# A change to a kernel

A Trainium2 kernel in raw Bass. Each change is traced through the code before it is run; then its result is given, and at the end why.

## The inputs

From the reference program:

~~~python
kernel_name = 'mk_perceiver_d1_seqx_r2_0635d6'
~~~

The reference program's inputs, by name, type and shape:

~~~text
x: float32 [32, 32, 1024]
ctx_512: float32 [32, 257, 256]
L0_xattn_Wq: float32 [1024, 1024]
L0_xattn_Wkv_expand: float32 [2048, 256]
L0_xattn_Wout: float32 [1024, 1024]
L0_attn_nu_log: float32 [128]
L0_attn_theta_log: float32 [128]
L0_attn_B_re: float32 [128, 1024]
L0_attn_B_im: float32 [128, 1024]
L0_attn_C_re: float32 [1024, 128]
L0_attn_C_im: float32 [1024, 128]
L0_attn_D: float32 [1024]
L0_ffn_in_gamma: float32 [1024]
L0_ffn_in_beta: float32 [1024]
L0_ffn_agg_w: float32 [1024, 1024]
L0_ffn_agg_b: float32 [1024]
L0_ffn_pn_gamma: float32 [1024]
L0_ffn_pn_beta: float32 [1024]
L0_ffn_d1_w: float32 [1024, 4096]
L0_ffn_d1_b: float32 [4096]
L0_ffn_d2_w: float32 [4096, 1024]
L0_ffn_d2_b: float32 [1024]
L0_ffn_bc_w: float32 [1024, 1024]
L0_ffn_bc_b: float32 [1024]
L0_ffn_gate_w: float32 [1024, 1024]
L0_ffn_gate_b: float32 [1024]
L0_ffn_out_gamma: float32 [1024]
L0_ffn_out_beta: float32 [1024]
~~~

## The kernel

This version passes the check below. Parts that the changes do not touch are left out, as marked.

~~~python
from contextlib import ExitStack
import concourse.bass as bass
from concourse import mybir
F32 = mybir.dt.float32
I32 = mybir.dt.int32
ALU = mybir.AluOpType
ACT = mybir.ActivationFunctionType
AX = mybir.AxisListType
P = 128
BANK = 512
TWO_PI = 6.283185307179586
MASKED = -1.0e38
# ... lines 13 to 17 left out
    def one(self, instruction, by=1):
# ... lines 19 to 26 left out
def build(nc, x, xT, ctxT_d, wkT_d, wvT_d, wqT_d, woT_d, bT_d, cT_d, nu_log, theta_log, Dskip,
          in_gamma, in_beta, agg_w, agg_b, pn_gamma, pn_beta, d1_w, d1_b, d2_w, d2_b,
          bc_w, bc_b, gate_w, gate_b, out_gamma, out_beta, out):
    NB, SQ, D = x.shape
    L = 256
    HEADS = 16
    HD = D // HEADS
    KD, KL = D // P, L // P
    BT = P // SQ
    G = NB // BT
    TG = G // 2
# ... lines 38 to 43 left out
    assert SQ == 32 and P == NST and L == 2 * P and W4 == 256 and H4 == 2 * BANK and TG * P == BANK
    x_t = x.rearrange("b s d -> (b s) d").rearrange("(g p) d -> g p d", p=P)
    out_t = out.rearrange("b s d -> (b s) d").rearrange("(g p) d -> g p d", p=P)
    with ExitStack() as ctx:
        mem = ctx.enter_context(nc.sbuf_tensor("mem", [P, 53200], F32))
# ... lines 49 to 61 left out
        R_O = R_WKV + KL * 2 * D
        R_WO = R_O + G * D
        R_BC = R_WO + KD * D
# ... lines 65 to 69 left out
        oT = shaped(take(G * D, R_O), g=G, k=KD, t=P)
        xcT = [shaped(take(KD * BANK, R_WO + g * KD * BANK), k=KD, t=BANK) for g in range(2)]
        woT = shaped(take(KD * D, R_WO), k=KD, n=D)
        ctxT = [shaped(take(KL * BANK, R_BC + 2 * D + g * KL * BANK), k=KL, t=BANK) for g in range(2)]
        bT = shaped(take(2 * D, R_BC), c=2, k=KD, n=NST)
        cT = shaped(take(2 * D, R_BC + 2 * D), c=2, n=D)
        gw = shaped(take(KD * D, R_WQ), k=KD, n=D)
        kT = shaped(take(4 * D, R_T), c=KD, t=BANK)
        v = shaped(take(4 * D, R_T + 4 * D), t=TG, n=D)
        R_U = R_T + 8 * D
        top[0] = R_U
        qT = shaped(take(4 * D), c=KD, t=BANK)
        soft = [shaped(take(HEADS * SQ), h=HEADS, k=SQ) for _ in range(2)]
        probsT = shaped(take(HEADS * P), h=HEADS, q=P)
        QUAD, TOK = KD // 2, 2 * P
# ... lines 85 to 89 left out
        lo, hi = slice(0, QUAD), slice(QUAD, KD)
        early, late = slice(0, TOK), slice(TOK, BANK)
        x_sum = [[shaped(take(D, R_U + (4 + i) * D), k=QUAD, t=TOK) for i in range(3)],
# ... lines 93 to 97 left out
        x1 = take(D, R_U + 4 * D)
        x1n = take(D, R_U + 5 * D)
# ... lines 100 to 103 left out
        stmp = shaped(take(2 * P), c=2, b=BT, t=SQ)
        R_H = top[0]
        hT = shaped(take(2 * P), c=2, b=BT, t=SQ)
        R_SKIP = top[0]
        dskip = take(D)
        diag = shaped(take(BANK, R_SKIP), t=TG, n=P)
        q_first, q_u2, q_u3 = take(TOK, R_H - TOK), take(TOK, R_H), take(TOK, R_SKIP + BANK)
        soft.append(shaped(take(HEADS * SQ, R_SKIP), h=HEADS, k=SQ))
# ... lines 112 to 122 left out
        last_product = shaped(take(BANK, R_T + D), w=2, m=2 * BT, t=SQ)
        th_old = take(W4, R_T + D + BANK)
        last_weight = shaped(take(2 * SQ, R_T + D + BANK + W4), w=2, t=SQ)
        h_last = shaped(take(2 * NB, R_T + D + BANK + W4 + 2 * SQ), c=2, b=NB)
        last_sum = shaped(take(4 * BT, R_T + D + BANK + W4 + 2 * SQ + 2 * NB), w=2, c=2, b=BT)
        row_pick = take(2 * NB - BT, R_T + D + BANK + W4 + 2 * SQ + 2 * NB + 4 * BT)
# ... lines 129 to 141 left out
        causal = take(SQ)
# ... lines 143 to 149 left out
        rs8 = take(G)
# ... lines 151 to 187 left out
        x2_d = nc.dram_tensor("x2_spill", [G, P, D], F32, kind="Internal").ap()
        gate_d = nc.dram_tensor("gate_spill", [G, P, D], F32, kind="Internal").ap()
        def bank(i, cols=BANK):
            return ps[:, i * BANK:i * BANK + cols]
        TA, TB = bank(0), bank(1)
# ... lines 193 to 209 left out
        wo_in = sem("wo_in")
        b_in, c_in = sem("b_in"), sem("c_in")
        c_negated = sem("c_negated")
        state_zero = sem("state_zero")
        mean_diag, mean_full, xc_ready = sem("mean_diag"), sem("mean_full"), sem("xc_ready")
        v8_ready, rs_ready = sem("v8_ready"), sem("rs_ready")
        proj_full, proj_evac = sem("proj_full"), sem("proj_evac")
        wq_sums, x_sums = sem("wq_sums"), sem("x_sums")
        q_full, q_read = sem("q_full"), sem("q_read")
# ... lines 219 to 221 left out
        dskip_loaded = sem("dskip_loaded")
# ... lines 223 to 226 left out
        o_full, o_evac = sem("o_full"), sem("o_evac")
        s_full, s_read = sem("s_full"), sem("s_read")
        shifted_ready = sem("shifted_ready")
        exp_ready = sem("exp_ready")
        pT_ready = sem("pT_ready")
        y_full, y_read = sem("y_full"), sem("y_read")
        x1n_ready = sem("x1n_ready")
# ... lines 234 to 267 left out
        passed_dve, passed_pe = sem("passed_dve"), sem("passed_pe")
        out_done = sem("out_done")
        block = ctx.enter_context(nc.Block())
        K0, V0, K1, V1, PROJ = 0, KD, 2 * KD, 3 * KD, 4 * KD
        NP = KD // 2
        P1, P6, P7, P5, P2, P4, P3 = range(1, 8)
        U2, U3, C22, U4, C11, C21, C12 = range(1, 8)
        Q_END = 7 * 2 * NP
# ... lines 276 to 282 stand in the diff
        OLD = G - 2
        FIRST = [8, 42, 66, 96, 123]
        GAPS = [(2, 0, 1)] + [(2, 2, 1)] * (STEPS - 1)
        HID_A, HID_B = 11, 18
        def gates_after(step, q):
            first = FIRST[step] + sum(GAPS[step])
            return first + (q + 1) * (FIRST[step + 1] - first) // PIECES
        def half_done(step, q):
# ... lines 291 to 300 left out
        def _(sp):
            sp.dma_start(ctxT[0], ctxT_d[0]).then_inc(ctx_in[0], 16)
            sp.dma_start(x_all[:, 0:TG, :], x_t[0:TG].rearrange("g p d -> p g d")).then_inc(xs_in[0], 16)
# ... lines 304 to 307 left out
            sp.dma_start(x_all[:, TG:G, :], x_t[TG:G].rearrange("g p d -> p g d")).then_inc(xs_in[1], 16)
# ... lines 309 to 312 left out
            for name, w in (("in_g", in_gamma), ("in_b", in_beta), ("agg_b", agg_b), ("pn_g", pn_gamma),
                            ("pn_b", pn_beta), ("d2_b", d2_b), ("bc_b", bc_b)):
                for j in range(NJ):
                    sp.dma_start(packed[name][32 * j:32 * j + 32, :],
                                 w[None, j * W4:(j + 1) * W4].broadcast_to([32, W4])).then_inc(par_loaded, 16)
            sp.wait_ge(q_full, Q_END)
            sp.dma_start(woT, woT_d).then_inc(wo_in, 16)
            sp.dma_start(bT, bT_d).then_inc(b_in, 16)
            sp.dma_start(gw, gate_w).then_inc(gw_loaded, 16)
            sp.wait_ge(proj_full, PROJ)
            sp.dma_start(cT, cT_d).then_inc(c_in, 16)
            def load_resident(r, signal):
# ... lines 325 to 332 stand in the diff
            sp.dma_start(shaped(ring[0], j=2, n=D), agg_w[0]).then_inc(slot_in[0], 16)
            def store_x2(g):
                sp.wait_ge(c_read, 2 * g + 3)
                sp.dma_start(x2_d[g, :, :], x2).then_inc(x2_stored, 16)
            def next_x(g):
# ... lines 338 to 343 stand in the diff
            for i in range(1, G // 2):
                next_x(2 * i)
                store_x2(2 * i - 2)
                next_x(2 * i + 1)
                store_x2(2 * i - 1)
                sp.wait_ge(y_full, 4 * i)
                load_resident(1 + i, res_o)
            sp.wait_ge(y_full, 2 * G)
# ... lines 352 to 357 left out
            for j in range(NJ):
                sp.dma_start(d1_bias[32 * j:32 * j + 32, :],
                             d1_b[None, j * H4:(j + 1) * H4].broadcast_to([32, H4])).then_inc(dbias_loaded, 16)
# ... lines 361 to 389 left out
            sp.dma_start(t_gamma, out_gamma[None, :].broadcast_to([P, D])).then_inc(tail_in, 16)
            sp.dma_start(t_beta, out_beta[None, :].broadcast_to([P, D])).then_inc(tail_in, 16)
# ... lines 392 to 409 left out
        def _(pool):
# ... lines 411 to 420 left out
            quad = shaped(probsT[:, 0, :], j=BT, k=SQ)
            then(nc.gpsimd.memset(quad, 0.0))
            then(nc.gpsimd.affine_select(out=quad, in_=quad, compare_op=ALU.is_ge, fill=MASKED, base=0,
                                         pattern=[[-SQ, BT], [-1, SQ]], channel_multiplier=1))
# ... lines 425 to 434 left out
            for g in range(2):
                tiles = slice(g * TG, (g + 1) * TG)
                pool.wait_ge(v8_ready, g + 1)
                power_of(rs8[:, tiles], veps8[:, tiles], power8[:, tiles]).then_inc(rs_ready, 1)
# ... lines 439 to 445 left out
            pool.wait_ge(q_full, 7 * NP)
# ... lines 447 to 449 left out
            def residual(g, xd=xd):
                pool.wait_ge(var_ready, g + 1)
                power_of(rstd, veps, power).then_inc(rstd_ready, 1)
                if xd is not xd_last and g:
                    pool.wait_ge(c_read, 2 * g + 1)
                pool.wait_ge(x1n_ready, g + 1)
                nc.gpsimd.tensor_tensor(xd, x1n, dskip, ALU.mult).then_inc(xd_half, 1)
                pool.wait_ge(xd_half, g + 1)
                nc.gpsimd.tensor_tensor(xd, xd, x1, ALU.add).then_inc(xd_ready, 1)
            pool.wait_ge(s_full, G)
# ... lines 460 to 462 left out
            ones_where_zero(row_pick[:, NB - BT:NB], 1 - SQ, [[-SQ, BT]]).then_inc(pick_ready, 1)
            pool.wait_ge(dskip_loaded, 16)
            for g in range(G - 1):
                residual(g)
            pool.wait_ge(zv_ready, 1)
            power_of(zscale[:, 0:OLD], vz[:, 0:OLD], powers8[:, 0:OLD]).then_inc(zr_ready, 1)
            residual(G - 1, xd_last)
# ... lines 470 to 480 left out
            for j in range(NJ):
                then(ones_where_zero(spread.rearrange("p g (q s) -> p g q s", q=BT), -32 * j,
                                     [[-BT, G], [-1, BT], [0, SQ]], 0.5))
# ... lines 484 to 492 left out
        def _(act):
# ... lines 494 to 503 left out
            def projected(p, dst):
                act.wait_ge(proj_full, p + 1)
                copy(dst, bank(p % 3)).then_inc(proj_evac, 1)
            def keys(p):
                if p == K1:
                    act.wait_ge(s_full, TG)
                projected(p, kT[:, p % KD, :])
            def values(p):
                if p == V1:
                    act.wait_ge(o_full, 2 * TG)
                t, n = divmod(p % KD, 2)
                projected(p, v[:, t, n * BANK:(n + 1) * BANK])
            def first_product(p):
                act.wait_ge(q_full, 7 * p + P1)
                if p:
                    act.wait_ge(q_read, 7 * (p - 1) + C11)
                copy(q_first, q_bank(p, P1)).then_inc(first_copied, 1)
            def exponentials(t):
# ... lines 522 to 528 stand in the diff
                    copy(oT[:, t, :, 64 * n:64 * n + 64], shaped(bank(4 + n), k=KD, t=64)).then_inc(o_evac, 1)
            for p in range(K0, V0):
                keys(p)
            for p in range(V0, K1):
                values(p)
            first_product(0)
            act.wait_ge(ssm_in, 32)
            nc.scalar.activation(ssm[:, 2:4], ssm[:, 0:2], ACT.Exp).then_inc(ssm_act, 1)
            first_product(1)
            first_product(2)
            act.wait_ge(ssm_arg, 1)
            nc.scalar.activation(ssm[:, 7:8], ssm[:, 4:5], ACT.Exp)
            nc.scalar.activation(ssm[:, 8:9], ssm[:, 5:6], ACT.Sin)
            nc.scalar.activation(ssm[:, 9:10], ssm[:, 5:6], ACT.Sin, scale=0.5).then_inc(ssm_act, 1)
            nc.scalar.activation(scratch, ssm[:, 0:1], ACT.Exp)
            first_product(3)
# ... lines 545 to 556 stand in the diff
            for p in range(K1, V1):
# ... lines 558 to 575 stand in the diff
                for c in range(2):
                    last = nc.scalar.activation(state[0][:, c, :, 16:16 + SQ],
                                                shaped(bank(6)[:, c * P:(c + 1) * P], b=BT, t=SQ),
                                                ACT.Copy, scale=gam)
                last.then_inc(bu_evac, 1)
            act.wait_ge(gam_ready, 1)
            act.wait_ge(const_ready, 2)
            act.sem_inc(bu_evac, 1)
# ... lines 584 to 586 left out
            last = x2_d.rearrange("g (b s) d -> (g b) s d", s=SQ)
            act.wait_ge(pick_ready, 1)
            act.wait_ge(x2_stored, 16 * OLD)
            for j in range(NJ):
                act.dma_start(th_old[32 * j:32 * j + OLD * BT, :], last[0:OLD * BT, SQ - 1, j * W4:(j + 1) * W4])\
# ... lines 592 to 595 left out
            def z_norm(t):
                act.wait_ge(zx_loaded, 16 * t + 16)
                act.wait_ge(zshift_ready, 1 if t < OLD else 2)
                nc.scalar.activation(zst, zst, ACT.Identity, scale=zscale[:, t:t + 1], bias=zshift[:, t:t + 1])\
                    .then_inc(z_ready, 1)
            def tanh(t, tile):
                act.wait_ge(g_read, 2 * t + 4)
                nc.scalar.activation(tile, tile, ACT.Tanh, scale=0.5).then_inc(tanh_ready, 1)
# ... lines 604 to 622 left out
            act.wait_ge(y_read, 2 * G)
# ... lines 624 to 648 left out
            nc.scalar.activation(t_gamma, t_gamma, ACT.Copy, scale=float(D) ** 0.5).then_inc(gamma_ready, 1)
# ... lines 650 to 658 left out
        def _(dve):
# ... lines 660 to 668 left out
            def norm(dst, src, n):
                dve.wait_ge(rstd_ready, n + 1)
                return nc.vector.tensor_scalar(dst, src, mv[:, 0:1], rstd, ALU.subtract, ALU.mult)
# ... lines 672 to 705 left out
            def tile_stats(t):
                if t % TG == 0:
                    dve.wait_ge(xs_in[t // TG], 16)
# ... lines 709 to 713 left out
            def mean_diagonals(g):
                tiles = slice(g * TG, (g + 1) * TG)
                ts(veps8[:, tiles], mv8[:, tiles, 1], LN_EPS, float(HD), ALU.add, ALU.mult).then_inc(v8_ready, 1)
                if g:
                    dve.wait_ge(mean_full, g)
                for t in range(TG):
                    last = ts(diag[:, t, :], ident, mv8[:, g * TG + t, 0:1], None, ALU.mult)
                last.then_inc(mean_diag, 1)
            def centre(g, ks):
                dve.wait_ge(mean_full, g + 1)
                dve.wait_ge(xT_in[g], 16)
                for k in ks:
                    tt(xcT[g][:, k, :], xcT[g][:, k, :], bank((3, 6)[g]), ALU.subtract).then_inc(xc_ready, 1)
# ... lines 727 to 737 left out
            def x_t1(g):
                dve.wait_ge(xc_ready, KD * (g + 1))
                if g:
                    dve.wait_ge(q_full, 7 * (NP - 1) + P1)
                tt(x_sum[g][0], xcT[g][:, lo, late], xcT[g][:, lo, early], ALU.subtract).then_inc(x_sums, 1)
            def x_t2(g):
                dve.wait_ge(x_sums, 4 * g + 1)
                if g:
                    dve.wait_ge(q_full, 7 * (NP - 1) + P7)
# ... lines 747 to 749 left out
            def x_t4(g):
                dve.wait_ge(x_sums, 4 * g + 2)
                if g:
                    dve.wait_ge(q_full, 7 * (NP - 1) + P2)
                tt(x_sum[g][2], xcT[g][:, hi, early], x_sum[g][1], ALU.subtract).then_inc(x_sums, 1)
            def u2(p):
                dve.wait_ge(first_copied, p + 1)
                dve.wait_ge(q_full, 7 * p + P6)
                if p:
                    dve.wait_ge(q_read, 7 * p)
                tt(q_u2, q_first, q_bank(p, P6), ALU.add).then_inc(q_read, 1)
            def u3(p):
                dve.wait_ge(q_full, 7 * p + P7)
# ... lines 763 to 770 stand in the diff
            def u4(p):
                tt(q_u2, q_u2, q_bank(p, P5), ALU.add).then_inc(q_read, 1)
            def quarter11(p):
                dve.wait_ge(q_full, 7 * p + P2)
                tt(qT[:, p % NP, early], q_first, q_bank(p, P2), ALU.add).then_inc(q_read, 1)
            def quarter21(p):
                dve.wait_ge(q_full, 7 * p + P4)
                tt(qT[:, NP + p % NP, early], q_u3, q_bank(p, P4), ALU.add).then_inc(q_read, 1)
            def quarter12(p):
                dve.wait_ge(q_full, 7 * p + P3)
# ... lines 781 to 788 stand in the diff
                for e in range(2):
                    ins = tt(sc[:, e::2, :], shaped(score_bank(t, e), h=HEADS // 2, k=SQ), mask, ALU.add)
                    chain.one(ins) if e == 0 else ins.then_inc(s_read, 1)
                dve.wait_ge(s_read, t + 1)
                then(nc.vector.reduce_max(mx, sc, axis=AX.X))
# ... lines 794 to 806 stand in the diff
                    dve.wait_ge(o_full, 2 * t)
                for j in range(BT):
                    r = slice(32 * j, 32 * j + 32)
                    last = nc.vector.transpose(probsT[r, :, 32 * j:32 * j + SQ], sc[r].rearrange("p h k -> p (h k)"))
                last.then_inc(pT_ready, 1)
            nc.vector.memset(kT[:, 0, :], 0.0).then_inc(warm_ready, 1)
            dve.wait_ge(const_ready, 1)
            for t in range(TG):
# ... lines 815 to 826 left out
            u2(0)
            tile_stats(6)
            u3(0)
# ... lines 830 to 837 left out
            quarter12(0)
            centre(1, range(4))
            u2(1)
            u3(1)
# ... lines 842 to 848 left out
            quarter12(1)
            angles()
            u2(2)
            u3(2)
# ... lines 853 to 858 left out
            quarter12(2)
            x_t1(1)
            u2(3)
            u3(3)
            x_t2(1)
            quarter22(3)
            u4(3)
            x_t3(1)
            x_t4(1)
            quarter11(3)
# ... lines 869 to 906 stand in the diff
            u4(7)
            quarter11(7)
# ... lines 909 to 926 stand in the diff
                settled()
                ins = nc.vector.bn_stats(s6[:, n, :], x1[:, h])
                if n == 0:
                    chain.one(ins)
                    return
                then(ins)
# ... lines 933 to 941 stand in the diff
                now, old = slice(16, 16 + SQ), slice(16 - s, 16 - s + SQ)
                to = dst[:, :, :, now] if l < 4 else hT
                then(stt(stmp.rearrange("p c b t -> p (c b) t"),
                         src.rearrange("p c b t -> p (c b) t")[:, :, old], a,
                         src.rearrange("p c b t -> p (c b) t")[:, :, now], ALU.mult, ALU.add))
                chain.one(stt(to[:, 0], src[:, 1, :, old], nb, stmp[:, 0], ALU.mult, ALU.add))
                ins = stt(to[:, 1], src[:, 0, :, old], b, stmp[:, 1], ALU.mult, ALU.add)
# ... lines 949 to 953 left out
            def last_weights():
                nc.vector.memset(last_weight[:, 0, SQ - 1:SQ], 1.0)
                then(nc.vector.memset(last_weight[:, 1, SQ - 1:SQ], 0.0))
                for l in range(5):
                    s = 2 ** l
                    near, far = slice(SQ - s, SQ), slice(SQ - 2 * s, SQ - s)
# ... lines 960 to 964 left out
            def last_state():
                dve.wait_ge(bu_evac, G + 1)
                u = state[0].rearrange("p c b t -> p (c b) t")[:, :, 16:16 + SQ]
                shape = [P, 2, 2 * BT, SQ]
                then(tt(last_product, u[:, None, :, :].broadcast_to(shape),
                        last_weight[:, :, None, :].broadcast_to(shape), ALU.mult))
                then(nc.vector.reduce_sum(last_sum.rearrange("p w c b -> p (w c b)"),
                                          last_product.rearrange("p w m t -> p (w m) t"), axis=AX.X))
                new = slice(NB - BT, NB)
                tt(h_last[:, 0, new], last_sum[:, 0, 0], last_sum[:, 1, 1], ALU.subtract).then_inc(hl_ready, 1)
                tt(h_last[:, 1, new], last_sum[:, 0, 1], last_sum[:, 1, 0], ALU.add).then_inc(hl_ready, 1)
            def add_half(g, n, xd, at):
                h = slice(n * BANK, (n + 1) * BANK)
                dve.wait_ge(c_full, 2 * g + n + 1)
                tt(x2[:, h], xd[:, h], bank(at + n), ALU.add).then_inc(c_read, 1)
# ... lines 980 to 988 left out
            def add_states(g, first):
                dve.wait_ge(xd_ready, g + 1)
                if not first:
                    dve.wait_ge(x2_stored, 16 * g)
                for n in range(2):
                    add_half(g, n, xd, 4)
                state_stats(g)
            def z_variances(lo, hi):
                dve.wait_ge(dve_chain, chain.n)
                ts(vz[:, lo:hi], mvz[:, lo:hi, 1], LN_EPS, None, ALU.add).then_inc(zv_ready, 1)
            def z_shifts(lo, hi, n):
# ... lines 1000 to 1008 stand in the diff
                dve.wait_ge(xd_ready, g)
                residual(g, 0)
                recurrence(g - 1)
                residual(g, 1)
                if g < G - 1:
                    add_states(g - 1, g == 1)
                if g == OLD:
# ... lines 1016 to 1025 left out
            def row_stats(src, factor, eps):
                then(nc.vector.bn_stats(s6f, src))
                st_n.one(tt(s24, s6f[:, None, :].broadcast_to([P, NJ, 6]),
                            group_mask[:, :, None].broadcast_to([P, NJ, 6]), ALU.mult))
                dve.wait_ge(st_full, st_n.n)
                settled()
                then(nc.vector.bn_aggr(mv, bank(7)[:, 0:24]))
# ... lines 1033 to 1041 left out
            then(tt(th, bank(6)[:, 0:W4], th_old, ALU.add))
# ... lines 1043 to 1047 left out
            then(tt(th, bank(6)[:, 0:W4], packed["agg_b"], ALU.add))
            def gate_sum(t, n):
                h = slice(n * BANK, (n + 1) * BANK)
# ... lines 1051 to 1054 left out
                tt(to[:, h], bank(4 + n), gate_bias[:, h], ALU.add).then_inc(g_read, 1)
            def hidden_sum(step, i):
                h = slice(i * BANK, (i + 1) * BANK)
                dve.wait_ge(slot_used, used_to(step, (i + 1) * KD - 1))
                tt(hid[:, h], bank(2 + i), d1_bias[:, h], ALU.add).then_inc(hsum_ready, 1)
# ... lines 1060 to 1066 left out
            for step in range(STEPS):
# ... lines 1068 to 1090 left out
                then(tt(th, bank(6)[:, 0:W4], thb, ALU.add))
# ... lines 1092 to 1094 left out
            for j in range(NJ):
                r = slice(32 * j, 32 * j + 32)
                last = tt(bcast[r, j, :], bank(6)[r, 0:W4], packed["bc_b"][r, :], ALU.add)
            last.then_inc(bc_ready, 1)
            gate_sum(G - 1, 1)
            def gated(t, n):
                h = slice(n * BANK, (n + 1) * BANK)
# ... lines 1102 to 1104 left out
                stt(gate_back[:, t, h], gate_back[:, t, h], 1.0, bank(2 + 2 * (t % 2) + n), ALU.add, ALU.mult)\
# ... lines 1106 to 1124 left out
            def finish(t):
                dve.wait_ge(rs_done, t + 1)
                dve.wait_ge(c_ready, t + 1)
                for n in range(2):
                    h = slice(n * BANK, (n + 1) * BANK)
                    dve.wait_ge(xb_full, 2 * t + n + 1)
                    stt(x_back[:, t, h], t_c[t % 2][:, h], t_rs[t % 2], bank((0, 6)[t % 2] + n), ALU.mult, ALU.add)\
# ... lines 1132 to 1149 left out
        def _(pe):
            A, B = Count(a_full), Count(b_full)
            def four(fulls, free, dst, blocks):
                if not (isinstance(fulls.term, int) and fulls.term + fulls.n == 0):
                    pe.wait_ge(free, fulls.term + fulls.n)
                for i, b in enumerate(blocks):
                    last = nc.tensor.transpose(dst[:, i * P:(i + 1) * P], b, ident)
                fulls.one(last)
# ... lines 1158 to 1161 left out
            def cols(ap, *ks):
                return [ap[:, k * P:(k + 1) * P] for k in ks]
            def product(dst, lhsTs, rhss):
                for k, (l, r) in enumerate(zip(lhsTs, rhss)):
                    last = nc.tensor.matmul(dst, l, r, start=(k == 0), stop=(k == len(lhsTs) - 1))
                return last
            def free_bank(p):
                if p >= 3:
                    pe.wait_ge(proj_evac, p - 2)
            def keys(p):
                c, g = p % KD, p // K1
# ... lines 1173 to 1177 left out
                product(bank(p % 3), [wkT[:, c // 2, k, (c % 2) * P:(c % 2 + 1) * P] for k in range(KL)],
                        [ctxT[g][:, k, :] for k in range(KL)]).then_inc(proj_full, 1)
            def values(p):
                t, n = divmod(p % KD, 2)
                g = p // V1
                if p == V0:
                    pe.wait_ge(wv_in, 16)
                free_bank(p)
                product(bank(p % 3), [ctxT[g][:, k, t * P:(t + 1) * P] for k in range(KL)],
                        [wvT[:, k, n * BANK:(n + 1) * BANK] for k in range(KL)]).then_inc(proj_full, 1)
            def quarter_product(to, w, xs):
                for k in range(QUAD):
                    last = nc.tensor.matmul(to, w[:, k, :], xs[:, k, :], start=k == 0, stop=k == QUAD - 1)
                last.then_inc(q_full, 1)
            def q1(p):
                c, g = p % NP, p // NP
                if g == 0:
                    pe.wait_ge(wq_in[c], 16)
                if c == 0:
                    pe.wait_ge(xc_ready, KD * g + QUAD)
                pe.wait_ge(q_read, 7 * (p - 1) + U4) if p else pe.wait_ge(proj_evac, K1 - 2)
                quarter_product(q_bank(p, P1), wqT[:, c, lo, 0:P], xcT[g][:, lo, early])
            def q6(p):
                c, g = p % NP, p // NP
                pe.wait_ge(wq_sums, 4 * c + 2)
                pe.wait_ge(x_sums, 4 * g + 2)
                pe.wait_ge(q_read, 7 * (p - 1) + C11) if p else pe.wait_ge(proj_evac, K1 - 1)
                quarter_product(q_bank(p, P6), wq_sum[c][1], x_sum[g][1])
            def q7(p):
                c, g = p % NP, p // NP
                pe.wait_ge(wq_sums, 4 * c + 3)
                pe.wait_ge(x_sums, 4 * g + 3)
                if p:
                    pe.wait_ge(q_read, 7 * (p - 1) + C21)
                quarter_product(q_bank(p, P7), wqT[:, c, lo, P:2 * P], xcT[g][:, lo, late])
            def q5(p):
                c, g = p % NP, p // NP
                pe.wait_ge(q_read, 7 * (p - 1) + C12) if p else pe.wait_ge(proj_evac, K1)
                quarter_product(q_bank(p, P5), wq_sum[c][0], x_sum[g][0])
            def q2(p):
                c, g = p % NP, p // NP
                pe.wait_ge(first_copied, p + 1)
                quarter_product(q_bank(p, P2), wqT[:, c, hi, 0:P], xcT[g][:, hi, early])
            def q4(p):
                c, g = p % NP, p // NP
                pe.wait_ge(x_sums, 4 * g + 4)
                pe.wait_ge(q_read, 7 * p + U2)
                quarter_product(q_bank(p, P4), wqT[:, c, hi, P:2 * P], x_sum[g][2])
            def q3(p):
                c, g = p % NP, p // NP
                pe.wait_ge(wq_sums, 4 * c + 4)
                pe.wait_ge(q_read, 7 * p + U3)
                quarter_product(q_bank(p, P3), wq_sum[c][2], xcT[g][:, hi, late])
            def means(g):
# ... lines 1232 to 1255 stand in the diff
                        for r in range(2):
                            pair = slice(64 * r, 64 * r + 64)
                            last = nc.tensor.matmul(bank(4 + r)[64 * e:64 * e + HD, c * 64:(c + 1) * 64],
                                                    v[pair, t % TG, h * HD:(h + 1) * HD], probsT[pair, h, pair],
                                                    start=True, stop=True)
                            if h == HEADS - 1:
                                last.then_inc(o_full, 1)
            pe.wait_ge(warm_ready, 1)
            for n in (BANK, BANK, BANK // 2):
                nc.tensor.matmul(bank(7, n), kT[:, 0, 0:P], kT[:, 0, 0:n], start=True, stop=True)
            pe.wait_ge(const_ready, 1)
            for p in range(K0, V0):
                keys(p)
            values(V0)
            values(V0 + 1)
            means(0)
            for p in range(V0 + 2, K1):
                values(p)
            def rest(p):
                q5(p)
                q2(p)
                q4(p)
                q3(p)
            q1(0)
            q6(0)
            q7(0)
            rest(0)
            q1(1)
            means(1)
# ... lines 1285 to 1321 stand in the diff
            keys(K1 + 1)
            pe.wait_ge(q_read, 7 * 2 * NP)
# ... lines 1324 to 1349 stand in the diff
                bank_b(*cols(x1n, 4, 5, 6, 7))
            def inputs(g):
                pe.wait_ge(bu_evac, g + 1)
                for c in range(2):
                    for k in range(KD):
                        if c == 0 and k == 0:
                            pe.wait_ge(a_free, A.n)
                        if c == 0 and k == 4:
                            pe.wait_ge(b_free, B.n)
                        last = nc.tensor.matmul(bank(6)[:, c * P:(c + 1) * P], bT[:, c, k, :], x1nT[:, k, :],
                                                start=(k == 0), stop=(k == KD - 1))
                last.then_inc(bu_full, 1)
            def outputs(g, first, at=4):
                pe.wait_ge(h_ready, g + 1)
                for n in range(2):
                    if not first:
# ... lines 1366 to 1382 stand in the diff
            for g in range(2, G):
                transpose_x1n(g - 1)
                project(g, 0)
                inputs(g - 1)
                project(g, 1)
                outputs(g - 1, False)
            transpose_x1n(G - 1)
# ... lines 1390 to 1399 left out
            def gates(count):
                for _ in range(count):
# ... lines 1402 to 1409 left out
                    for j in range(NJ):
                        r = slice(32 * j, 32 * j + 32)
                        last = nc.tensor.matmul(bank(4 + n)[r, :], zT[:, k, r], gw[:, k, n * BANK:(n + 1) * BANK],
                                                start=(k == 0), stop=(k == KD - 1))
                    if k == KD - 1:
                        last.then_inc(g_full, 1)
                    if u == 2 * KD - 1 and t + 1 < G:
                        z_transposes(t + 1)
            def stats(n):
                pe.wait_ge(st_in, n)
                nc.tensor.matmul(bank(7)[:, 0:24], same_row, small[:, 107:131], start=True, stop=True)\
# ... lines 1421 to 1427 left out
            def rows_product(n, chunks):
                for c in range(2):
                    k = 2 * n + c
                    for j in range(NJ):
                        last = nc.tensor.matmul(bank(6)[32 * j:32 * j + 32, 0:W4],
# ... lines 1433 to 1435 left out
                return last
            def last_tokens():
                def rows(j):
                    return bank(6)[32 * j:32 * j + 32, 0:W4]
# ... lines 1440 to 1448 left out
                for c in range(2):
                    for j in range(NJ):
                        last = nc.tensor.matmul(rows(j), h_last[:, c, :], cT[:, c, j * W4:(j + 1) * W4],
                                                start=False, stop=(c == 1))
                last.then_inc(cl_full, 1)
# ... lines 1454 to 1472 left out
            for step in range(STEPS):
# ... lines 1474 to 1481 left out
                for q in range(PIECES):
# ... lines 1483 to 1498 left out
                    if q < D1P:
# ... lines 1500 to 1502 left out
                        for j in range(NJ):
                            last = nc.tensor.matmul(bank(2 + i)[32 * j:32 * j + 32, :],
                                                    tT[:, k % 2, 32 * (k // 2):32 * (k // 2) + 32],
                                                    piece[:, j, :], start=(k == 0), stop=(k == KD - 1))
                    else:
# ... lines 1508 to 1512 left out
                        for jj in range(2):
                            j = 2 * jp + jj
                            for n in range(NJ):
                                last = nc.tensor.matmul(bank(6)[32 * n:32 * n + 32, 0:W4],
# ... lines 1517 to 1519 left out
                    if q not in RESIDENT_Q:
                        used.one(last)
# ... lines 1522 to 1526 left out
            for n in range(AGG):
                pe.wait_ge(bc_in[n], 16)
                last = rows_product(n, shaped(bc_slot[n], j=2, n=D))
            last.then_inc(bc_full, 1)
# ... lines 1531 to 1533 left out
            def broadcast(t):
                for n in range(2):
                    if t >= 2:
                        pe.wait_ge(bb_read, 2 * t - 3 + n)
                    nc.tensor.matmul(bank(2 + 2 * (t % 2) + n), spread[:, t, :],
                                     bcast.rearrange("p j n -> p (j n)")[:, n * BANK:(n + 1) * BANK],
                                     start=True, stop=True).then_inc(bb_full, 1)
            def skipped(t):
                pe.wait_ge(x2_in[t], 16)
                for n in range(2):
                    h = slice(n * BANK, (n + 1) * BANK)
                    if t >= 2:
                        pe.wait_ge(fin_ready, 2 * t - 3 + n)
                    to = bank((0, 6)[t % 2] + n)
# ... lines 1548 to 1601 left out
~~~

## The check

Each version is built for the chip and then run in the instruction-level simulator with its race detector on. The run must end, and the outputs must be finite and agree with the reference within bounds. A version can fail by a data race, a semaphore race, a deadlock, NaN or inf, wrong values, a read of memory that it has not written, or a refusal by the build. The simulator fills memory that was never written with NaN and refuses most reads of bytes that still belong to an earlier tile.

## Change 1, to the kernel above

~~~diff
--- before.py
+++ after.py
@@ -276,7 +276,9 @@
         def q_bank(p, product):
             return bank((1, 2, 3, 0)[(7 * p + product - P1) % 4], TOK)
         def score_bank(t, e):
-            return bank((4 if t == 1 else 6) + e, TOK)
+            if t < TG:
+                return bank(4 + 2 * (t // 2) + e)[:, t % 2 * TOK:(t % 2 + 1) * TOK]
+            return bank((4 if t == TG + 1 else 6) + e, TOK)
         RESIDENT_Q = [2, 4, 5, 8, 9, 12, 14, 16, 18, 20, 22, 24, 27, 29]
         STREAMED_Q = [q for q in range(PIECES) if q not in RESIDENT_Q]
         AGG = KD // 2
@@ -325,8 +327,6 @@
                 sp.dma_start(as_piece(resident[r], RESIDENT_Q[r]), piece_source(RESIDENT_Q[r])).then_inc(signal, 16)
             for r in range(2):
                 load_resident(r, res_wkv)
-            sp.wait_ge(pT_ready, 6)
-            sp.dma_start(dskip, Dskip[None, :].broadcast_to([P, D])).then_inc(dskip_loaded, 16)
             sp.wait_ge(s_full, G)
             sp.dma_start(x_in, x_t[0, :, :]).then_inc(x_loaded, 16)
             sp.dma_start(gate_bias, gate_b[None, :].broadcast_to([P, D])).then_inc(gbias_loaded, 16)
@@ -338,6 +338,8 @@
                 sp.wait_ge(y_read, 2 * g)
                 sp.dma_start(x_in, x_t[g, :, :]).then_inc(x_loaded, 16)
             next_x(1)
+            sp.wait_ge(pT_ready, G)
+            sp.dma_start(dskip, Dskip[None, :].broadcast_to([P, D])).then_inc(dskip_loaded, 16)
             sp.wait_ge(o_full, 2 * G)
             for m in (1, 2):
                 sp.dma_start(shaped(ring[m], j=2, n=D), agg_w[m]).then_inc(slot_in[m], 16)
@@ -522,7 +524,7 @@
                 act.wait_ge(shifted_ready, t + 1)
                 if t % TG == 0:
                     act.wait_ge(rs_ready, t // TG + 1)
-                nc.scalar.activation(soft[t % 3], soft[t % 3], ACT.Exp, scale=rs8[:, t:t + 1]).then_inc(exp_ready, 1)
+                nc.scalar.activation(soft[(t + 1) % 3], soft[(t + 1) % 3], ACT.Exp, scale=rs8[:, t:t + 1]).then_inc(exp_ready, 1)
             def attended(t):
                 for n in range(2):
                     act.wait_ge(o_full, 2 * t + n + 1)
@@ -545,12 +547,12 @@
             first_product(4)
             exponentials(0)
             exponentials(1)
-            exponentials(2)
             first_product(5)
             attended(0)
             attended(1)
+            exponentials(2)
+            first_product(6)
             exponentials(3)
-            first_product(6)
             attended(2)
             first_product(7)
             attended(3)
@@ -558,18 +560,16 @@
                 keys(p)
             values(V1)
             values(V1 + 1)
-            exponentials(TG)
-            values(V1 + 2)
-            values(V1 + 3)
-            exponentials(TG + 1)
-            values(V1 + 4)
-            values(V1 + 5)
-            exponentials(TG + 2)
-            attended(TG)
+            exponentials(4)
+            for p in range(V1 + 2, V1 + 6):
+                values(p)
+            exponentials(5)
             values(V1 + 6)
             values(V1 + 7)
-            exponentials(TG + 3)
-            for t in range(TG + 1, G):
+            exponentials(6)
+            attended(4)
+            exponentials(7)
+            for t in range(5, G):
                 attended(t)
             def bu(g):
                 act.wait_ge(bu_full, g + 1)
@@ -763,8 +763,6 @@
                 dve.wait_ge(q_read, 7 * p + U2)
                 tt(q_u3, q_u2, q_bank(p, P7), ALU.add).then_inc(q_read, 1)
             def quarter22(p):
-                if p == NP:
-                    dve.wait_ge(s_full, TG)
                 dve.wait_ge(q_full, 7 * p + P5)
                 dve.wait_ge(q_read, 7 * p + U3)
                 tt(qT[:, NP + p % NP, late], q_u3, q_bank(p, P5), ALU.add).then_inc(q_read, 1)
@@ -781,8 +779,8 @@
                 dve.wait_ge(q_read, 7 * p + U4)
                 tt(qT[:, p % NP, late], q_u2, q_bank(p, P3), ALU.add).then_inc(q_read, 1)
             def shifted(t):
-                dve.wait_ge(s_full, t + 1)
-                sc = soft[t % 3]
+                dve.wait_ge(s_full, t + 2 - t % 2 if t < TG else t + 1)
+                sc = soft[(t + 1) % 3]
                 if t >= 3:
                     dve.wait_ge(pT_ready, t - 2)
                 mask = causal[:, None, :].broadcast_to([P, HEADS // 2, SQ])
@@ -794,13 +792,13 @@
                 tt(sc, sc, mx[:, :, None].broadcast_to([P, HEADS, SQ]), ALU.subtract)\
                     .then_inc(shifted_ready, 1)
             def weights(t):
-                sc = soft[t % 3]
+                sc = soft[(t + 1) % 3]
                 dve.wait_ge(exp_ready, t + 1)
                 then(nc.vector.reduce_sum(rs, sc, axis=AX.X))
                 then(nc.vector.reciprocal(ri, rs))
                 then(tt(sc, sc, ri[:, :, None].broadcast_to([P, HEADS, SQ]), ALU.mult))
             def turned_weights(t):
-                sc = soft[t % 3]
+                sc = soft[(t + 1) % 3]
                 if t == 0:
                     dve.wait_ge(probs_zero, 1)
                 if t:
@@ -869,38 +867,38 @@
             quarter21(3)
             quarter12(3)
             u2(4)
+            u3(4)
             shifted(0)
-            u3(4)
-            shifted(1)
-            shifted(2)
-            weights(0)
             quarter22(4)
             u4(4)
+            shifted(1)
             quarter11(4)
-            turned_weights(0)
+            weights(0)
             quarter21(4)
             quarter12(4)
+            turned_weights(0)
+            u2(5)
+            u3(5)
             weights(1)
-            u2(5)
-            turned_weights(1)
-            u3(5)
-            shifted(3)
             quarter22(5)
             u4(5)
+            turned_weights(1)
             quarter11(5)
+            shifted(2)
             quarter21(5)
+            quarter12(5)
+            shifted(3)
             weights(2)
-            quarter12(5)
-            turned_weights(2)
             u2(6)
             u3(6)
-            weights(3)
+            turned_weights(2)
             quarter22(6)
             u4(6)
-            turned_weights(3)
             quarter11(6)
             quarter21(6)
+            weights(3)
             quarter12(6)
+            turned_weights(3)
             u2(7)
             u3(7)
             quarter22(7)
@@ -909,18 +907,12 @@
             quarter21(7)
             quarter12(7)
             powers()
-            shifted(TG)
-            for t in range(TG, G):
-                if t + 1 < G:
-                    shifted(t + 1)
-                weights(t)
-                turned_weights(t)
-            dve.wait_ge(c_in, 16)
-            nc.vector.tensor_scalar_mul(cT[:, 1, :], cT[:, 1, :], -1.0).then_inc(c_negated, 1)
             def residual(g, n):
                 h = slice(n * BANK, (n + 1) * BANK)
                 if n == 0:
                     dve.wait_ge(x_loaded, 16 * g + 16)
+                if g == 0:
+                    dve.wait_ge(pT_ready, G - 2 + n)
                 dve.wait_ge(y_full, 2 * g + n + 1)
                 tt(x1[:, h], x_in[:, h], bank(2 + n), ALU.add).then_inc(y_read, 1)
                 dve.wait_ge(y_read, 2 * g + n + 1)
@@ -933,9 +925,8 @@
                 settled()
                 then(nc.vector.bn_aggr(mv, s6))
                 nc.vector.tensor_scalar_add(veps, mv[:, 1:2], LN_EPS).then_inc(var_ready, 1)
-                if g == 0:
-                    dve.wait_ge(o_full, 2 * G)
-                norm(x1n, x1, g).then_inc(x1n_ready, 1)
+                if g:
+                    norm(x1n, x1, g).then_inc(x1n_ready, 1)
             def level(l):
                 s, src, dst = 2 ** l, state[l % 2], state[(l + 1) % 2]
                 a, b, nb = (apow[:, l, i:i + 1] for i in range(3))
@@ -1000,9 +991,25 @@
                 dve.wait_ge(zr_ready, n)
                 then(tt(zshift[:, lo:hi], mvz[:, lo:hi, 0], zscale[:, lo:hi], ALU.mult))
                 ts(zshift[:, lo:hi], zshift[:, lo:hi], -1.0, None, ALU.mult).then_inc(zshift_ready, 1)
+            shifted(4)
+            weights(4)
+            turned_weights(4)
+            shifted(5)
+            weights(5)
+            shifted(6)
+            turned_weights(5)
+            weights(6)
+            shifted(7)
+            residual(0, 0)
+            weights(7)
+            turned_weights(6)
+            residual(0, 1)
+            turned_weights(7)
+            dve.wait_ge(c_in, 16)
+            nc.vector.tensor_scalar_mul(cT[:, 1, :], cT[:, 1, :], -1.0).then_inc(c_negated, 1)
             dve.sem_inc(c_read, 1)
-            residual(0, 0)
-            residual(0, 1)
+            dve.wait_ge(o_full, 2 * G)
+            norm(x1n, x1, 0).then_inc(x1n_ready, 1)
             last_weights()
             for g in range(1, G):
                 bank_b(x1nT[:, 4:8, :])
@@ -1232,24 +1239,28 @@
                 pe.wait_ge(mean_diag, g + 1)
                 nc.tensor.matmul(bank((3, 6)[g]), ones, diag.rearrange("p t n -> p (t n)"), start=True, stop=True)\
                     .then_inc(mean_full, 1)
-            def score(t):
-                pe.wait_ge(q_read, 7 * NP * (t // TG + 1))
-                pe.wait_ge(proj_evac, V0 if t < TG else V1)
-                if t >= 2:
-                    pe.wait_ge(s_read, 1 if t == 2 else t)
-                m = (t % TG) * P
-                for c in range(KD):
+            def score(t, cs=range(KD)):
+                for c in cs:
+                    pe.wait_ge(q_read, 7 * (NP * (t // TG) + c % NP + 1))
+                    if t >= TG:
+                        pe.wait_ge(proj_evac, K1 + c + 1)
                     for e in range(2):
                         for j in range(BT):
-                            r, q = slice(64 * e, 64 * e + HD), slice(m + 32 * j, m + 32 * j + SQ)
+                            r, q = slice(64 * e, 64 * e + HD), slice(t % TG * P + 32 * j, t % TG * P + 32 * j + SQ)
                             last = nc.tensor.matmul(score_bank(t, e)[32 * j:32 * j + SQ, c * SQ:(c + 1) * SQ],
                                                     qT[r, c, q], kT[r, c, q], start=True, stop=True)
-                last.then_inc(s_full, 1)
+                    if c == KD - 1:
+                        last.then_inc(s_full, 1)
+            def score_all(c):
+                for t in range(TG):
+                    score(t, [c])
             def weighted(t):
                 pe.wait_ge(pT_ready, t + 1)
                 pe.wait_ge(proj_evac, (V0 if t < TG else V1) + 2 * (t % TG) + 2)
                 if t:
                     pe.wait_ge(o_evac, 2 * t)
+                if t == TG:
+                    pe.wait_ge(s_read, TG + 2)
                 for c in range(KD):
                     for e in range(2):
                         h = 2 * c + e
@@ -1285,37 +1296,69 @@
             q6(1)
             q7(1)
             rest(1)
-            for p in (2, 3):
-                q1(p)
-                q6(p)
-                q7(p)
-                rest(p)
+            pe.wait_ge(xc_ready, 2 * KD)
+            q1(2)
+            score_all(0)
+            q6(2)
+            q7(2)
+            q5(2)
+            score_all(4)
+            q2(2)
+            q4(2)
+            score_all(1)
+            q3(2)
+            q1(3)
+            score_all(5)
+            q6(3)
+            q7(3)
+            score_all(2)
+            q5(3)
+            q2(3)
+            score_all(6)
+            q4(3)
+            q3(3)
             q1(4)
+            score_all(3)
             q6(4)
-            score(0)
-            score(1)
             q7(4)
-            q5(4)
-            score(2)
-            q2(4)
-            score(3)
-            q4(4)
-            q3(4)
+            score_all(7)
+            rest(4)
             q1(5)
             q6(5)
-            weighted(0)
             q7(5)
             q5(5)
+            weighted(0)
             q2(5)
-            weighted(1)
             q4(5)
             q3(5)
-            for p in (6, 7):
-                q1(p)
-                q6(p)
-                q7(p)
-                weighted(p - 4)
-                rest(p)
+            weighted(1)
+            q1(6)
+            q6(6)
+            q7(6)
+            q5(6)
+            q2(6)
+            q4(6)
+            weighted(2)
+            q3(6)
+            q1(7)
+            q6(7)
+            q7(7)
+            q5(7)
+            weighted(3)
+            q2(7)
+            q4(7)
+            q3(7)
+            def project(g, n, ks=range(KD)):
+                if n == 0 and ks[0] == 0:
+                    pe.wait_ge(o_evac, 2 * g + 2)
+                if g and ks[0] == 0:
+                    pe.wait_ge(y_read, 2 * g - 1 + n)
+                for k in ks:
+                    last = nc.tensor.matmul(bank(2 + n), oT[:, g, k, :], woT[:, k, n * BANK:(n + 1) * BANK],
+                                            start=(k == 0), stop=(k == KD - 1))
+                if ks[-1] == KD - 1:
+                    last.then_inc(y_full, 1)
+            first, second = range(KD // 2), range(KD // 2, KD)
             pe.wait_ge(q_read, 7 * (2 * NP - 1) + U4)
             keys(K1)
             pe.wait_ge(q_read, 7 * (2 * NP - 1) + C11)
@@ -1324,26 +1367,33 @@
             for p in range(K1 + 2, V1):
                 keys(p)
             values(V1)
+            pe.wait_ge(s_read, TG)
             score(4)
-            values(V1 + 1)
-            values(V1 + 2)
+            for p in range(V1 + 1, V1 + 4):
+                values(p)
+            pe.wait_ge(o_evac, 2 * TG)
             score(5)
-            values(V1 + 3)
-            values(V1 + 4)
+            for p in range(V1 + 4, V1 + 7):
+                values(p)
+            pe.wait_ge(s_read, TG + 1)
             score(6)
-            values(V1 + 5)
+            values(V1 + 7)
+            pe.wait_ge(wo_in, 16)
+            pe.wait_ge(proj_evac, PROJ - 2)
+            project(0, 0, first)
+            weighted(4)
+            project(0, 0, second)
+            pe.wait_ge(s_read, TG + 3)
             score(7)
-            weighted(4)
-            values(V1 + 6)
-            values(V1 + 7)
+            project(0, 1, first)
             weighted(5)
-            def project(g, n):
-                if n == 0:
-                    pe.wait_ge(o_evac, 2 * g + 2)
-                if g:
-                    pe.wait_ge(y_read, 2 * g - 1 + n)
-                product(bank(2 + n), [oT[:, g, k, :] for k in range(KD)],
-                        [woT[:, k, n * BANK:(n + 1) * BANK] for k in range(KD)]).then_inc(y_full, 1)
+            project(0, 1, second)
+            project(1, 0, first)
+            weighted(6)
+            project(1, 0, second)
+            project(1, 1, first)
+            weighted(7)
+            project(1, 1, second)
             def transpose_x1n(g):
                 pe.wait_ge(x1n_ready, g + 1)
                 bank_a(*cols(x1n, 0, 1, 2, 3))
@@ -1366,17 +1416,10 @@
                         pe.wait_ge(c_read, 2 * g + n)
                     product(bank(at + n), [hT[:, c].rearrange("p b t -> p (b t)") for c in range(2)],
                             [cT[:, c, n * BANK:(n + 1) * BANK] for c in range(2)]).then_inc(c_full, 1)
-            pe.wait_ge(wo_in, 16)
             pe.wait_ge(b_in, 16)
             pe.wait_ge(proj_evac, PROJ)
-            project(0, 0)
-            weighted(6)
-            project(0, 1)
-            weighted(7)
-            project(1, 0)
             transpose_x1n(0)
             inputs(0)
-            project(1, 1)
             pe.wait_ge(c_negated, 1)
             pe.wait_ge(o_evac, 2 * G)
             outputs(0, True)
~~~

### Trace

1. The hunks in order.
 - `score_bank`: tiles 0-3 go to halves of banks 4/5 (t=0,1) and 6/7 (t=2,3); t=5 uses 4/5, and 4, 6, 7 use 6/7.
 - SP: the `dskip` load moves after `next_x(1)`, with `pT_ready` G instead of 6.
 - ACT: `soft[(t + 1) % 3]`; exponentials reordered in both halves.
 - `quarter22`: the `s_full` wait is dropped.
 - `shifted`: new `s_full` count; new soft index in `shifted`, `weights` and `turned_weights`.
 - DVE: order for p=4..6 altered; the second half interleaves `residual(0, n)`; `norm(x1n, x1, 0)` is split off.
 - PE: `score` per chunk, `score_all`, an added `s_read` wait in `weighted`, an added `xc_ready` wait, split `project`, new order.

2. Sizes: D=1024, KD=8, NP=4, TG=4, G=8, K1=16, V1=24, PROJ=32. A score half is 8 chunks × 32 = 256 columns = TOK, so two tiles fill one 512-column bank. Every score matmul is `start=True, stop=True`. Clearing the bank's bits leaves a neighbour's data intact, as the PSUM page of the Trainium skill states, and nothing accumulates there. Row tile e always writes bank 4+e or 6+e, so different row tiles do not share a bank.

3. Are the operands of early scores ready? `score(t,[c])` waits for `q_read` 7*(c%4+1). Product p writes qT[p%4] and qT[4+p%4], so c=0 and c=4 need 7, c=3 and c=7 need 28. No `proj_evac` wait is left for t<4, but `q5(0)` already waited for `proj_evac` K1=16, covering keys 0-7. For t≥4 the count K1+c+1 is exactly key chunk c.

4. Bank 6 holds `means(1)`, read by `centre(1, ...)`. Each of its eight subtractions increments `xc_ready`; `pe.wait_ge(xc_ready, 2 * KD)` precedes `score_all(0)`. Can that wait hang before `q1(2)`? It needs the second half of centre(1) ahead of `u2(2)` on DVE. That call is in an omitted part. It precedes `x_t1(1)`, hence lies in 842-848 or 853-858. The seven-line gap has room beyond its quarter calls; no printed line places it after `u2(2)`. This remains an unseen point, not a finding.

5. First-half waits on PE: `score_all(1)` needs 14, already exceeded by `q4(2)`'s 16. `score_all(2)` needs 21, from `quarter12(2)`, whose `q3(2)` is issued. `score_all(3)` needs 28, from `quarter12(3)`, after `q3(3)`. None waits on a later PE instruction.

6. Does dropping `s_full` in `quarter22(4)` expose qT[4, late]? DVE runs `shifted(0)` first, waiting for `s_full` 2. That increment belongs to score(1,[7]), after all of `score_all(4)`; matmuls complete in order. `quarter11(4)` writes qT[0, early], whose reader `score_all(0)` is older still. For `quarter22(7)`, which writes qT[7, late], `shifted(2)` has already waited for 4. The hazard is closed.

7. `shifted` counts: t=0 and 1 wait for 2; t=2 and 3 wait for 4. Both tiles of a shared bank are written before DVE reads either, so PE and DVE do not collide. `weighted(0)` overwrites banks 4/5 after `pT_ready` 1; DVE issues `turned_weights(0)` after `shifted(1)` and its `s_read` 2 wait. Tiles 2 and 3 are read before `score(4)` through `s_read` 4.

8. DVE, ACT and PE for p=4..7. `weights(0)` needs exponential 0, which follows `first_product(4)`. `u2(5)` needs `first_product(5)`, after exponentials 0 and 1; both shifts are earlier. PE's `weighted(0)` follows `q5(5)` and needs turned 0, before `u2(5)`. `turned_weights(1)` needs `o_full` 2; `quarter11(5)` then needs `q2(5)`, behind weighted(0). `weights(2)` needs ACT past `attended(1)`, which needs `weighted(1)`, with turned 1 and `o_evac` 2 available. `weights(3)` needs exponential 3 after `first_product(6)`: q1(6) is issued. `quarter12(6)` needs q3(6), behind `weighted(2)`, whose turned 2 is done. `turned_weights(3)` needs `o_full` 6. `weighted(3)` gets `o_evac` 6 from attended(2). No cycle.

9. Soft buffers: t=0..7 use 1,2,0,1,2,0,1,2. Reuse waits for `pT_ready` t-2, the tile three earlier. x_sum[0][0] lies over soft 0/1; its last reader q5(3) precedes the `s_full` increments. soft[2] shares the start of dskip, with last users t=1, 4, 7, so `pT_ready` 8 protects the moved DMA. q_u3 at R_SKIP+BANK is outside soft[2] and dead by then.

10. x1 lies over soft[0] (half 0) and soft[1] (half 1). `residual(0,0)` waits for `pT_ready` 6: tile 5, the last in soft[0]. `residual(0,1)` waits for 7: tile 6, the last in soft[1]. Tile 7 is in soft[2]. x1n lies over probsT, and its norm follows `o_full` 2*G. mv is untouched by the printed instructions between bn_aggr and norm. The addresses of s6, mx and rs are left out, so whether weights(7) could touch s6 cannot be read here.

11. Second half on PE. score(5) writes 4/5 after `o_evac` 8. weighted(4) waits for `s_read` 6, covering shifted(5). score(6) waits for 5 and score(7) for 7, protecting 6/7. project(0,0) writes bank 2: the last value product there is p=29, and `proj_evac` 30 covers it; bank 3 is clear after `q_read` 56. Splitting keeps start only at k=0, and weighted writes other banks in between.

12. Cycle check: ACT exponentials(5) follows values up to p=29; PE issues these after score(5), with `free_bank(30)` needing 28. shifted(6) needs score(6), already ahead of project(0,0). `residual(0,0)` needs `y_full` 1, from before score(7). weights(7) needs exponential 7 after attended(4), already possible. turned 6 needs `o_full` 12: weighted(5) has turned 5 and `o_evac` 10. residual(0,1) needs `y_full` 2, next on PE. project(1,0) needs `y_read` 1, weighted(6) turned 6, project(1,1) `y_read` 2; turned 7 needs `o_full` 14. Every link points backward.

13. SP: `next_x(1)` waits for `y_read` 2, then `pT_ready` 8; neither depends on dskip, which Pool uses only after `dskip_loaded`. The x_in, gate_bias and ring[0] loads lose the earlier `pT_ready` 6 but keep `s_full` G. Their addresses are left out. `inputs(0)` on bank 6 follows x1n_ready, hence shifted(7); `outputs(0)` waits for `o_evac` 16.

14. The riskiest new access is x1 over live soft buffers, closed by `dve.wait_ge(pT_ready, G - 2 + n)` together with the new index. Bank 6 reuse is closed by the `xc_ready` wait. The residual doubts are unseen placements: centre(1), s6 and the early SP targets. The printed lines point to a run that ends with correct values.

Verdict before the run: it passes the check (chance of passing: 85 in 100).

### Result

The version passed the check. It also gave the right result on a Trainium2 chip.

## Why change 1 passed

A near version failed with a data race:

~~~text
RaceCondition: Single-core race (core 0)
WRITE(mem) without proper synchronization with prior op READ(mem) which is DVE instruction #257, but this WRITE is only synchronized with DVE instructions through #256.
Prior Instruction I-1452 : DVE StreamTranspose wait:S[o_full]>=12 out=[dt.float32@mem_set+46080:[[53200, 32], [128, 16], [1, 32]]] in=[dt.float32@mem_set+45568:[[53200, 32], [1, 512]]] 
Current Instruction I-1457 : DVE TensorTensor wait:S[y_full]>=2 out=[dt.float32@mem_set+45568:[[53200, 128], [1, 512]]] in=[dt.float32@mem_set+41472:[[53200, 128], [1, 512]], dt.float32@ps_set+1536:[[4096, 128], [1, 512]]] op=AluOpType.add  update:S[y_read]++1
~~~

From that version to this one:

~~~diff
--- before.py
+++ after.py
@@ -912,4 +912,6 @@
                 if n == 0:
                     dve.wait_ge(x_loaded, 16 * g + 16)
+                if g == 0:
+                    dve.wait_ge(pT_ready, G - 2 + n)
                 dve.wait_ge(y_full, 2 * g + n + 1)
                 tt(x1[:, h], x_in[:, h], bank(2 + n), ALU.add).then_inc(y_read, 1)
~~~

`x1 = take(D, R_U + 4 * D)` lies over `soft[0]` and `soft[1]`. The change runs `residual(0, 1)` directly after `turned_weights(6)`, and tile 6 uses `soft[(6 + 1) % 3]`, which is `soft[1]`. `dve.wait_ge(pT_ready, G - 2 + n)` then waits for 7, the increment on the last transpose of tile 6.

The near version lacks only that wait. Its message names this pair: the StreamTranspose I-1452 (`wait:S[o_full]>=12`, so tile 6) reads 512 columns from 45568. The add I-1457 (`wait:S[y_full]>=2`) writes the same columns. Synchronization reached only DVE #256, and the read is #257.

The rule is the message's: DVE program order alone does not order a write after an earlier read.

In half 0 the dependent steps of `weights(6)` and the `s_read` wait of `shifted(7)` already stand between tile 5's transposes and the write, so the wait for 6 is likely redundant.

In the kernel before the change, all tiles came first. `turned_weights(7)` waited for `o_full` 14, hence `weighted(6)` and `pT_ready` 7, which covered half 0. Half 1 followed the `y_read` wait and chained statistics of half 0, issued after tile 7's transposes. Tile 7 now sits in `soft[2]`, outside `x1`.

The trace in hindsight. The forecast was right; step 10 decided it, with step 9's buffer map.
Step 5, "exceeded by `q4(2)`'s 16": false; `7 * p + U2` is 15, still above 14.
Step 12, "PE issues these after score(5)": false for most of the values up to 29; PE issues products 24 to 27 before `score(5)`, and of these values only 28 and 29 after it. No cycle follows.
Step 4 rested on the unseen place of `centre(1, ...)`; the completed run settles that it does not deadlock. Step 10's doubt on `s6` and step 13's on SP targets rested on left-out addresses; the pass raised no race there. The message also puts `x_in` at 40960, the start of `qT`, whose score reads `s_full` G covers.

To carry over. When a DVE write is moved next to earlier DVE reads and its buffer aliases theirs, map each half to its last reader and require an explicit drain or a semaphore wait on that reader's completion, on a later DVE compute instruction's, or on that of another engine's instruction that had itself waited for one of these, as `weighted(6)` had for `pT_ready` 7.
